# A change to a kernel

A Trainium2 kernel in raw Bass. Each change is traced through the code before it is run; then its result is given, and at the end why.

## The inputs

From the reference program:

~~~python
kernel_name = 'mk_cond_resid_d2_seqx_r4_9ea1a3'
_drawn_inputs = setup_inputs
def setup_inputs(seed: int=0):
    np.random.seed(seed)
    _w = jnp.asarray
    def _rec_inputs():
        import jax
        import jax.numpy as jnp
        _rk = jax.random.key(seed)
        x = -7.109e-05 + 0.9999 * jax.random.normal(jax.random.fold_in(_rk, 1), (8, 256, 1024), jnp.float32)
        _lenS = 256 - jax.random.randint(jax.random.fold_in(_rk, 7), (8,), 0, max(1, 256 // 4) + 1, jnp.int32)
        _lenS2 = 256 - jax.random.randint(jax.random.fold_in(_rk, 8), (8,), 0, max(1, 256 // 4) + 1, jnp.int32)
        itok_B_1_14 = jax.random.randint(jax.random.fold_in(_rk, 11), (8,), 1, 15, jnp.int32)
        itok_B_0_7 = jax.random.randint(jax.random.fold_in(_rk, 12), (8,), 0, 8, jnp.int32)
        return (x, itok_B_1_14, itok_B_0_7)
    x, itok_B_1_14, itok_B_0_7 = _rec_inputs()
    def _L0_cond_setup():
        import jax, jax.numpy as jnp
        import numpy as np
        B, S, D_IN = (8, 512, 1024)
        A, D_OUT = (16, 1024)
        key = jax.random.key(seed)
        k1, k2, k3 = jax.random.split(key, 3)
        x = jax.random.normal(k1, (B, S, D_IN), dtype=jnp.float32)
        weight = jax.random.normal(k2, (A, D_OUT, D_IN), dtype=jnp.float32) * 0.02
        adapter_ids = jax.random.randint(k3, (B,), 0, A, dtype=jnp.int64)
        return {'x': x, 'weight': weight, 'adapter_ids': adapter_ids}
    _L0_cond_all = _L0_cond_setup()
    _L0_cond_in = {k: v for k, v in _L0_cond_all.items() if k in ('weight',)}
    del _L0_cond_all
    def _L1_cond_setup():
        import jax, jax.numpy as jnp
        import numpy as np
        TOP_K = 2
        LANG_BIAS = 5.0
        SCALING = 32.0 / 16.0
        LANGUAGE_PAD_ID = -1
        key = jax.random.key(seed)
        ks = jax.random.split(key, 6)
        B, T, D, O, E, R = (4, 512, 1024, 1024, 8, 16)
        x = jax.random.normal(ks[0], (B, T, D), dtype=jnp.float32)
        language_ids = jax.random.randint(ks[1], (B,), 0, E).astype(jnp.int64)
        W = jax.random.normal(ks[2], (O, D), dtype=jnp.float32) * (1.0 / np.sqrt(D))
        Wr = jax.random.normal(ks[3], (E, D), dtype=jnp.float32) * (1.0 / np.sqrt(D))
        A = jax.random.normal(ks[4], (E, R, D), dtype=jnp.float32) * (1.0 / np.sqrt(D))
        Bm = jax.random.normal(ks[5], (O, R), dtype=jnp.float32) * 0.0
        Bm = jnp.broadcast_to(Bm, (E, O, R)) + jax.random.normal(ks[5], (E, O, R), dtype=jnp.float32) * 0.02
        return {'x': x, 'language_ids': language_ids, 'W': W, 'Wr': Wr, 'A': A, 'B': Bm}
    _L1_cond_all = _L1_cond_setup()
    _L1_cond_in = {k: v for k, v in _L1_cond_all.items() if k in ('W', 'Wr', 'A', 'B')}
    del _L1_cond_all
    return {'x': x, 'itok_B_1_14': itok_B_1_14, 'itok_B_0_7': itok_B_0_7, 'L0_cond_weight': _L0_cond_in['weight'], 'L1_cond_W': _L1_cond_in['W'], 'L1_cond_Wr': _L1_cond_in['Wr'], 'L1_cond_A': _L1_cond_in['A'], 'L1_cond_B': _L1_cond_in['B']}
def setup_inputs(seed=0):
    import zlib
    import numpy as np
    out = dict(_drawn_inputs(seed))
    spreads = {}
    factors = {'L1_cond_Wr': 2.95}
    for name, (base, spread) in spreads.items():
        noise = np.random.default_rng([zlib.crc32(name.encode()), seed]).standard_normal(out[name].shape)
        drawn = base * np.exp(spread * noise) if base else spread * noise
        out[name] = jnp.asarray(drawn.astype(out[name].dtype))
    for name, factor in factors.items():
        out[name] = (out[name] * factor).astype(out[name].dtype)
    return out
~~~

## The kernel

This version passes the check below.

~~~python
from contextlib import ExitStack
import concourse.bass as bass
from concourse import mybir
F32 = mybir.dt.float32
F32R = mybir.dt.float32r
BF16 = mybir.dt.bfloat16
I32 = mybir.dt.int32
U32 = mybir.dt.uint32
ALU = mybir.AluOpType
ACT = mybir.ActivationFunctionType
P = 128
NB = 8
TOK = 256
D = 1024
K = D // P
OT = D // P
NE = 8
R = 16
ER = NE * R
NT = TOK // P
LANG_BIAS = 5.0
OUT_N = [256, 384, 384]
ROW = D + ER + NE
TURN = OUT_N[0]
AR = ER + NE
H = ROW // 2
Q = H // 2
KC = K // 2
HK = KC * P
RING = 6
XP = 4
COLD = 8
WARM = 6
ASIS = 2
STEPS = 9
B11, B21, B22, T1, T2, T3, T4 = range(7)
B12 = T4
PLAIN = 1
A11, A12, A22 = range(3)
S2, S3, S1, S4 = range(4)
A21 = S4
CD, CX, CC, CB = 0, 2, 4, 6
PRODUCTS = ["P1", "P2", "P6", "P7", "P4", "P5", "P3"]
SNAPS = ["s1", "u2", "u3", "p5"]
def diagonal(k):
    at = (ROW - TURN + k * P) if k * P < TURN else (AR + k * P - TURN)
    if at + P <= H:
        return [(0, at, 0, P)]
    if at >= H:
        return [(1, at - H, 0, P)]
    return [(0, at, 0, H - at), (1, 0, H - at, P - H + at)]
def build(nc, xT, adapter_ids, lang_ids, w_adapt, w_res, b_lora, out):
    with ExitStack() as ctx:
        def sb(name, shape, dt=F32):
            return ctx.enter_context(nc.sbuf_tensor(name, shape, dt))
        def sb_two(name, shape, dt, other, other_shape, other_dt):
            at = (nc.sbuf_base + 31) // 32 * 32
            first = sb(name, shape, dt)
            return first, nc.alloc_sbuf_tensor_at(other, other_shape, other_dt, offset=at)
        def sem(name):
            return ctx.enter_context(nc.semaphore(name))
        w_at, w_hl, w_raw = [], [], []
        for i in range(7):
            w_at.append((nc.sbuf_base + 31) // 32 * 32)
            both = sb_two(f"w_hl{i}", [P, KC, 2, H], F32R, f"w_raw{i}", [P, KC, 2, H], F32)
            w_hl.append(both[0])
            w_raw.append(both[1])
        b_hl, b_raw = sb_two("b_hl", [P, 2, D], F32R, "b_raw", [P, 2, D], F32)
        a_hl, a_raw = sb_two("a_hl", [P, RING, 2, HK], F32R, "a_raw", [P, RING, 2, HK], F32)
        early_hl, early_raw = zip(*((nc.alloc_sbuf_tensor_at(f"early_hl{i}", [P, 4, 2, HK], F32R, offset=at),
                                     nc.alloc_sbuf_tensor_at(f"early_raw{i}", [P, 4, 2, HK], F32, offset=at))
                                    for i, at in enumerate(w_at[T1:T4])))
        x_hl, s_hl = sb_two("x_hl", [P, K, 2, TOK], F32R, "s_hl", [P, 4, 2, KC, P], F32R)
        x_raw = sb("x_raw", [P, K, TOK])
        y_hl = sb("y_hl", [P, 3, 2, KC, P], F32R)
        out_sb = sb("out_sb", [P, NT, ROW])
        ident = sb("ident", [P, P])
        iota8 = sb("iota8", [P, NE])
        lang_sb = sb("lang_sb", [P, NB], I32)
        bias = sb("bias", [P, NB * NE])
        logits = sb("logits", [P, NE])
        top = sb("top", [P, 8])
        top_at = sb("top_at", [P, 8], U32)
        spare = sb("spare", [P, 1])
        e2 = sb("e2", [P, 1])
        half = sb("half", [P, 1])
        p1 = sb("p1", [P, 1])
        p2 = sb("p2", [P, 1])
        g1 = sb("g1", [P, NE])
        g2 = sb("g2", [P, NE])
        gate = sb("gate", [P, NE])
        hgT_hl = sb("hgT_hl", [P, NT, 2, P], F32R)
        ps = ctx.enter_context(nc.psum_tensor("ps", [P, 8, 512], F32))
        lang_in = sem("lang_in")
        x_in = [sem(f"x_in{i}") for i in range(XP)]
        a_in = [sem(f"a_in{i}") for i in range(RING)]
        first_in = [sem(f"first_in{i}") for i in range(2)]
        early_in = [sem(f"early_in{i}") for i in range(2 * OT - RING)]
        w_in = [sem(f"w_in{k}") for k in range(K)]
        b_in = sem("b_in")
        zeros_set = sem("zeros_set")
        consts = sem("consts")
        bias_done = sem("bias_done")
        w_diag = sem("w_diag")
        w_high = sem("w_high")
        w_split = sem("w_split")
        b_high = sem("b_high")
        b_split = sem("b_split")
        t_sum = [sem(f"t_sum{i}") for i in range(4)]
        t_high = [sem(f"t_high{i}") for i in range(4)]
        t_split = [sem(f"t_split{i}") for i in range(4)]
        x_high = sem("x_high")
        x_split = sem("x_split")
        a_high = sem("a_high")
        a_split = sem("a_split")
        half_done = sem("half_done")
        y_part = sem("y_part")
        y_sum = sem("y_sum")
        y_high = sem("y_high")
        y_split = sem("y_split")
        a21_high = sem("a21_high")
        a21_split = sem("a21_split")
        b12_used = sem("b12_used")
        a21_used = sem("a21_used")
        h_done = sem("h_done")
        s_sum = sem("s_sum")
        s_high = sem("s_high")
        s_split = sem("s_split")
        product = sem("product")
        snap = sem("snap")
        hg_sum = sem("hg_sum")
        step = sem("step")
        exp_done = sem("exp_done")
        hg_done = sem("hg_done")
        hgT_done = sem("hgT_done")
        hgT_high = sem("hgT_high")
        hgT_split = sem("hgT_split")
        lora_done = sem("lora_done")
        evac_plain = sem("evac_plain")
        evac = sem("evac")
        stored = [sem(f"stored{t}") for t in range(NT)]
        def products_by(b, name, run):
            return (b - PLAIN) * 14 + PRODUCTS.index(name) * 2 + run + 1
        def snaps_by(b, name, run):
            return (b - PLAIN) * 8 + SNAPS.index(name) * 2 + run + 1
        def wait_evac(engine, b, piece):
            if 0 <= b < PLAIN:
                engine.wait_ge(evac_plain, b * 8 + piece + 1)
            elif b >= PLAIN:
                engine.wait_ge(evac, (b - PLAIN) * 8 + piece + 1)
        def banks(b):
            return [at + run for at in ((CC, CX, CB, CD) if b < PLAIN else (CD, CB, CC, CX)) for run in range(2)]
        def wait_bank(engine, b, bank):
            if b >= 0:
                wait_evac(engine, b, banks(b).index(bank))
        def stage1_bank(o):
            return (CD, CD + 1, CB, CB + 1)[o % 4]
        def h_bank(b, t):
            return banks(b)[4 * t]
        def result(b, piece):
            skip = AR if piece % 4 == 0 else 0
            return banks(b)[piece], slice(skip, Q), piece // 4, slice((piece % 4) * Q + skip, (piece % 4 + 1) * Q)
        def ring(b, m):
            return m if b == 0 else RING + (b - 1) * 2 * OT + m
        def half_row(b, m, tensors, early):
            if b == 0 and m >= RING:
                return early[(m - RING) // 4][:, (m - RING) % 4]
            return tensors[:, ring(b, m) % RING]
        def plain_operand(k, side):
            return ((B11, B12) if k < KC else (B21, B22))[side]
        def y_of(side, t):
            return x_raw[:, side * KC:(side + 1) * KC, t * P:(t + 1) * P]
        def diagonals(k):
            return sum(len(diagonal(j)) for j in range(k + 1))
        def splits(k):
            return k + 1 if k < KC else 2 * (k + 1) - KC
        def half_of(op, h):
            return 1 - h if op == T4 else h
        def load_first_x(engine, i):
            ks = slice(i * K // XP, (i + 1) * K // XP)
            engine.dma_start(x_raw[:, ks, :], xT[0, :, ks, :]).then_inc(x_in[i], 16)
        S_AT = {S1: (1, 1), S2: (0, 0), S3: (0, 1), S4: (1, 0)}
        block = ctx.enter_context(nc.Block())
        @block.sync
        def _(sp):
            def adapter(b):
                return sp.value_load(adapter_ids[0:1, bass.ds(b, 1)], min_val=0, max_val=w_adapt.shape[0] - 1)
            def load_x(b):
                if b == 1:
                    sp.wait_ge(a21_split, 1)
                    sp.wait_ge(b12_used, 1)
                else:
                    sp.wait_ge(s_split, (b - PLAIN) * 4)
                for i in range(XP):
                    ks = slice(i * K // XP, (i + 1) * K // XP)
                    sp.dma_start(x_raw[:, ks, :], xT[b, :, ks, :]).then_inc(x_in[i], 16)
            def load_a(b, a_id, m):
                g = ring(b, m)
                if b == 0 and m >= RING:
                    landed = early_in[m - RING]
                else:
                    landed = a_in[g % RING]
                    if g >= 2 * RING:
                        sp.wait_ge(half_done, g - 2 * RING + 2 * OT + 1)
                    elif g >= RING:
                        sp.wait_ge(half_done, g - RING + 1)
                at = slice(m % 2 * HK, (m % 2 + 1) * HK)
                sp.dma_start(half_row(b, m, a_raw, early_raw)[:, 1, :], w_adapt[a_id, m // 2, :, at]).then_inc(landed, 16)
            def load_half(to, k, side, landed):
                if side == 0:
                    sp.dma_start(to, w_res[k, :, TURN:TURN + H]).then_inc(landed, 16)
                else:
                    sp.dma_start(to[:, 0:ROW - TURN - H], w_res[k, :, TURN + H:ROW]).then_inc(landed, 16)
                    sp.dma_start(to[:, ROW - TURN - H:H], w_res[k, :, 0:TURN]).then_inc(landed, 16)
            def load_w(k):
                for side in range(2):
                    load_half(w_raw[plain_operand(k, side)][:, k % KC, 1, :], k, side, w_in[k])
            def load_b():
                sp.dma_start(b_raw[:, 1, 0:D - TURN], b_lora[:, TURN:D]).then_inc(b_in, 16)
                sp.dma_start(b_raw[:, 1, D - TURN:D], b_lora[:, 0:TURN]).then_inc(b_in, 16)
            def store(b, t, part):
                rows = slice(t * P, (t + 1) * P)
                if part == 0:
                    wait_evac(sp, b, 4 * t + 3)
                    sp.dma_start(out[b, rows, TURN:D], out_sb[:, t, AR:AR + D - TURN]).then_inc(stored[t], 16)
                else:
                    sp.dma_start(out[b, rows, 0:TURN], out_sb[:, t, ROW - TURN:ROW]).then_inc(stored[t], 16)
            a_id = adapter(0)
            for i in range(2):
                at = slice(i * HK // 2, (i + 1) * HK // 2)
                sp.dma_start(a_raw[:, 0, 1, at], w_adapt[a_id, 0, :, at]).then_inc(first_in[i], 16)
            for i in range(XP // 2, XP):
                load_first_x(sp, i)
            for m in range(1, 10):
                load_a(0, a_id, m)
            sp.dma_start(lang_sb[:], lang_ids).then_inc(lang_in, 16)
            for m in range(10, 2 * OT, 2):
                load_w((m - 10) // 2)
                load_a(0, a_id, m)
                load_a(0, a_id, m + 1)
            for k in range(3, K):
                load_w(k)
            a_id = adapter(1)
            load_b()
            for m in range(RING):
                load_a(1, a_id, m)
            load_x(1)
            a_next = adapter(2)
            for b in range(1, NB):
                for m in range(RING, 2 * OT):
                    load_a(b, a_id, m)
                    at = m - RING
                    if at in (0, 2, 4, 6):
                        store(b - 1, at // 4, at // 2 % 2)
                if b + 1 < NB:
                    a_id = a_next
                    for m in range(RING):
                        load_a(b + 1, a_id, m)
                    load_x(b + 1)
                    if b + 2 < NB:
                        a_next = adapter(b + 2)
            for t in range(NT):
                store(NB - 1, t, 0)
                store(NB - 1, t, 1)
            for t in range(NT):
                sp.wait_ge(stored[t], 32 * NB)
        @block.gpsimd
        def _(pool):
            iota_be = out_sb[:, 1, 0:NB * NE]
            nc.gpsimd.memset(ident[:], 0.0).then_inc(consts, 1)
            pool.wait_ge(consts, 1)
            nc.gpsimd.affine_select(out=ident[:], in_=ident[:], compare_op=ALU.not_equal, fill=1.0, base=0,
                                    pattern=[[-1, P]], channel_multiplier=1).then_inc(consts, 1)
            nc.gpsimd.iota(iota8[:], pattern=[[1, NE]], base=0, channel_multiplier=0,
                           allow_small_or_imprecise_dtypes=True).then_inc(consts, 1)
            nc.gpsimd.iota(iota_be, pattern=[[0, NB], [1, NE]], base=0, channel_multiplier=0,
                           allow_small_or_imprecise_dtypes=True).then_inc(consts, 1)
            pool.wait_ge(consts, 4)
            for k in range(K):
                pool.wait_ge(w_in[k], 48)
                for side, at, first, n in diagonal(k):
                    to = w_raw[plain_operand(k, side)][:, k % KC, 1, at:at + n]
                    nc.gpsimd.tensor_tensor(to, to, ident[:, first:first + n], ALU.add).then_inc(w_diag, 1)
        @block.scalar
        def _(act):
            def high_x(b, i):
                act.wait_ge(x_in[i], 16 * b + 16)
                if b == 1:
                    act.wait_ge(half_done, b * 2 * OT)
                    if i == A21:
                        act.wait_ge(a21_used, 1)
                elif b > 0:
                    act.wait_ge(product, products_by(b - 1, {S2: "P6", S3: "P7", S1: "P5", S4: "P3"}[i], 1))
                ks = slice(i * K // XP, (i + 1) * K // XP)
                nc.scalar.copy(x_hl[:, ks, 0, :], x_raw[:, ks, :]).then_inc(x_high, 1)
            def high_a(b, m):
                if b == 0 and m >= RING:
                    act.wait_ge(early_in[m - RING], 16)
                else:
                    g = ring(b, m)
                    act.wait_ge(a_in[g % RING], 16 * (g // RING + (0 if g % RING == 0 else 1)))
                nc.scalar.copy(half_row(b, m, a_hl, early_hl)[:, 0, :],
                               half_row(b, m, a_raw, early_raw)[:, 1, :]).then_inc(a_high, 1)
            def high_y(b, o):
                act.wait_ge(y_sum, b * OT + o + 1)
                if o < KC:
                    nc.scalar.copy(y_hl[:, A11, 0, o, :], x_raw[:, o, 0:P]).then_inc(y_high, 1)
                else:
                    nc.scalar.copy(y_hl[:, A12:A22 + 1, 0, o - KC, :],
                                   x_raw[:, o, :].rearrange("p (t n) -> p t n", t=NT)).then_inc(y_high, 1)
            def high_w(k):
                act.wait_ge(w_in[k], 48)
                act.wait_ge(w_diag, diagonals(k))
                for op in ((B11,) if k < KC else (B21, B22)):
                    nc.scalar.copy(w_hl[op][:, k % KC, 0, :], w_raw[op][:, k % KC, 1, :]).then_inc(w_high, 1)
            def high_b():
                act.wait_ge(b_in, 32)
                nc.scalar.copy(b_hl[:, 0, :], b_raw[:, 1, :]).then_inc(b_high, 1)
            def high_t(op, k):
                act.wait_ge(t_sum[op - T1], k + 1)
                if op == T4:
                    act.wait_ge(b12_used, 1)
                    act.wait_ge(t_sum[T1 - T1], k + 1)
                    act.wait_ge(t_sum[T3 - T1], k + 1)
                nc.scalar.copy(w_hl[op][:, k, half_of(op, 0), :],
                               w_raw[op][:, k, half_of(op, 1), :]).then_inc(t_high[op - T1], 1)
            def high_a21(b):
                act.wait_ge(half_done, (b + 1) * 2 * OT)
                act.wait_ge(y_sum, (b + 1) * OT)
                nc.scalar.copy(s_hl[:, A21, 0], y_of(0, 1)).then_inc(a21_high, 1)
            def high_s(b, s):
                act.wait_ge(s_sum, (b - PLAIN) * 4 + {S1: 1, S3: 2, S2: 3, S4: 4}[s])
                nc.scalar.copy(s_hl[:, s, 0], y_of(*S_AT[s])).then_inc(s_high, 1)
            def snapshot(b, name, run):
                after, bank, t, col = {"s1": ("P1", CX, 0, 0), "u2": ("P6", CX, 0, H),
                                       "u3": ("P7", CX, 1, 0), "p5": ("P5", CB, 1, H)}[name]
                act.wait_ge(product, products_by(b, after, run))
                act.wait_ge(stored[t], 32 * b)
                col += run * Q
                nc.scalar.copy(out_sb[:, t, col:col + Q], ps[:, bank + run, 0:Q]).then_inc(snap, 1)
            def weight_of_second(b, t):
                act.wait_ge(step, STEPS * (b * NT + t) + 2)
                nc.scalar.activation(e2[:], top[:, 0:1], ACT.Exp, bias=top[:, 1:2],
                                     scale=-1.0).then_inc(exp_done, 1)
            def high_hgT(b, t):
                act.wait_ge(hgT_done, b * NT + t + 1)
                nc.scalar.copy(hgT_hl[:, t, 0, :], ps[:, h_bank(b, t), Q:Q + P]).then_inc(hgT_high, 1)
            def plain_result(b, piece):
                bank, cols, t, to = result(b, piece)
                if b > 0:
                    act.wait_ge(stored[t], 32 * b)
                act.wait_ge(lora_done, b * 8 + piece + 1)
                nc.scalar.copy(out_sb[:, t, to], ps[:, bank, cols]).then_inc(evac_plain, 1)
            def stage1(b):
                for o in range(OT):
                    if b == 0:
                        for m in (2 * o + RING + 2, 2 * o + RING + 3):
                            if m < 2 * OT:
                                high_a(b, m)
                        high_y(b, o)
                        if o >= 2:
                            high_w(o - 2)
                        continue
                    m = 2 * o + 4
                    if RING <= m < 2 * OT:
                        high_a(b, m)
                    high_y(b, o)
                    if RING <= m < 2 * OT:
                        high_a(b, m + 1)
                    if b == PLAIN:
                        high_t(T3 if o < KC else T2, o % KC)
                        if o >= KC:
                            high_t(T4, o - KC)
            def stage2_first():
                high_a21(0)
                for k in range(OT - 2, K):
                    high_w(k)
                high_b()
                for i in range(XP - 1):
                    high_x(1, i)
                for m in range(RING):
                    high_a(1, m)
                high_x(1, XP - 1)
                weight_of_second(0, 0)
                high_hgT(0, 0)
                weight_of_second(0, 1)
                for piece in range(2):
                    plain_result(0, piece)
                high_hgT(0, 1)
                for piece in range(2, 8):
                    plain_result(0, piece)
            def stage2(b):
                more = b + 1 < NB
                snapshot(b, "s1", 0)
                snapshot(b, "s1", 1)
                for s in (S2, S3, S1, S4):
                    high_s(b, s)
                if b == PLAIN:
                    for k in range(KC):
                        high_t(T1, k)
                snapshot(b, "u2", 0)
                weight_of_second(b, 0)
                snapshot(b, "u2", 1)
                if more:
                    high_a(b + 1, 0)
                    high_a(b + 1, 1)
                snapshot(b, "u3", 0)
                if more:
                    high_a(b + 1, 2)
                    high_a(b + 1, 3)
                snapshot(b, "u3", 1)
                high_hgT(b, 0)
                if more:
                    high_x(b + 1, S2)
                    high_x(b + 1, S3)
                weight_of_second(b, 1)
                if more:
                    high_a(b + 1, 4)
                    high_a(b + 1, 5)
                snapshot(b, "p5", 0)
                snapshot(b, "p5", 1)
                if more:
                    high_x(b + 1, S1)
                high_hgT(b, 1)
                if more:
                    high_x(b + 1, S4)
            for i in range(XP // 2):
                load_first_x(act, i)
            for i in range(XP):
                high_x(0, i)
            for m in range(ASIS, RING + 2):
                high_a(0, m)
            for b in range(NB):
                stage1(b)
                if b == 0:
                    stage2_first()
                else:
                    stage2(b)
        @block.vector
        def _(dve):
            def low(to, raw, high):
                return nc.vector.tensor_tensor(to, raw, high.bitcast(F32), ALU.subtract)
            def low_x(b, i):
                ks = slice(i * K // XP, (i + 1) * K // XP)
                dve.wait_ge(x_high, b * XP + i + 1)
                low(x_hl[:, ks, 1, :], x_raw[:, ks, :], x_hl[:, ks, 0, :]).then_inc(x_split, 1)
            def low_a(b, m):
                dve.wait_ge(a_high, b * 2 * OT + m + 1 - ASIS)
                hl = half_row(b, m, a_hl, early_hl)
                low(hl[:, 1, :], half_row(b, m, a_raw, early_raw)[:, 1, :], hl[:, 0, :]).then_inc(a_split, 1)
            def sum_y(b, o):
                dve.wait_ge(half_done, b * 2 * OT + 2 * o + 2)
                if b == 0 and o == 0:
                    dve.wait_ge(x_split, XP)
                y = x_raw[:, o, :]
                if b <= PLAIN:
                    nc.vector.tensor_tensor(y, ps[:, stage1_bank(o), 0:TOK], y, ALU.add).then_inc(y_sum, 1)
                else:
                    nc.vector.tensor_tensor(y, ps[:, stage1_bank(o), 0:TOK], y, ALU.add).then_inc(y_part, 1)
                    dve.wait_ge(y_part, (b - PLAIN - 1) * OT + o + 1)
                    nc.vector.tensor_tensor(y, ps[:, stage1_bank(o), TOK:2 * TOK], y, ALU.add).then_inc(y_sum, 1)
            def low_y(b, o):
                dve.wait_ge(y_high, b * OT + o + 1)
                if o < KC:
                    low(y_hl[:, A11, 1, o, :], x_raw[:, o, 0:P], y_hl[:, A11, 0, o, :]).then_inc(y_split, 1)
                else:
                    low(y_hl[:, A12:A22 + 1, 1, o - KC, :], x_raw[:, o, :].rearrange("p (t n) -> p t n", t=NT),
                        y_hl[:, A12:A22 + 1, 0, o - KC, :]).then_inc(y_split, 1)
            def low_w(k):
                for op in ((B11,) if k < KC else (B21, B22)):
                    dve.wait_ge(w_high, splits(k) - (op == B21))
                    if op == B11:
                        dve.wait_ge(t_sum[T1 - T1], k + 1)
                    elif op == B21:
                        dve.wait_ge(t_sum[T4 - T1], k - KC + 1)
                    else:
                        dve.wait_ge(t_sum[T2 - T1], k - KC + 1)
                        dve.wait_ge(t_sum[T3 - T1], k - KC + 1)
                    low(w_hl[op][:, k % KC, 1, :], w_raw[op][:, k % KC, 1, :],
                        w_hl[op][:, k % KC, 0, :]).then_inc(w_split, 1)
            def sum_t1(k):
                dve.wait_ge(half_done, RING + min(k + 2, 4))
                dve.wait_ge(w_diag, diagonals(k))
                nc.vector.tensor_tensor(w_raw[T1][:, k, 1, :], w_raw[B12][:, k, 1, :], w_raw[B11][:, k, 1, :],
                                        ALU.subtract).then_inc(t_sum[T1 - T1], 1)
            def sums_t(k):
                dve.wait_ge(half_done, 2 * OT)
                dve.wait_ge(w_diag, diagonals(k + KC))
                b12, b21, b22, t1, t2, t3 = (w_raw[op][:, k, 1, :] for op in (B12, B21, B22, T1, T2, T3))
                nc.vector.tensor_tensor(t3, b22, b12, ALU.subtract).then_inc(t_sum[T3 - T1], 1)
                dve.wait_ge(t_sum[T1 - T1], k + 1)
                nc.vector.tensor_tensor(t2, b22, t1, ALU.subtract).then_inc(t_sum[T2 - T1], 1)
                dve.wait_ge(t_sum[T2 - T1], k + 1)
                nc.vector.tensor_tensor(w_raw[T4][:, k, half_of(T4, 1), :], b21, t2,
                                        ALU.subtract).then_inc(t_sum[T4 - T1], 1)
            def low_b():
                dve.wait_ge(b_high, 1)
                low(b_hl[:, 1, :], b_raw[:, 1, :], b_hl[:, 0, :]).then_inc(b_split, 1)
            def low_t(op, k):
                dve.wait_ge(t_high[op - T1], k + 1)
                if op == T1:
                    dve.wait_ge(t_sum[T2 - T1], k + 1)
                if op == T2:
                    dve.wait_ge(t_sum[T4 - T1], k + 1)
                low(w_hl[op][:, k, half_of(op, 1), :], w_raw[op][:, k, half_of(op, 1), :],
                    w_hl[op][:, k, half_of(op, 0), :]).then_inc(t_split[op - T1], 1)
            def low_a21(b):
                dve.wait_ge(a21_high, b + 1)
                low(s_hl[:, A21, 1], y_of(0, 1), s_hl[:, A21, 0]).then_inc(a21_split, 1)
            def sums_of_y(b):
                a11, a12, a21, a22 = y_of(0, 0), y_of(1, 0), y_of(0, 1), y_of(1, 1)
                n = (b - PLAIN) * 4
                dve.wait_ge(y_split, (b + 1) * OT)
                nc.vector.tensor_tensor(a22, a21, a22, ALU.add).then_inc(s_sum, 1)
                dve.wait_ge(s_sum, n + 1)
                nc.vector.tensor_tensor(a21, a11, a21, ALU.subtract).then_inc(s_sum, 1)
                dve.wait_ge(s_sum, n + 2)
                nc.vector.tensor_tensor(a11, a22, a11, ALU.subtract).then_inc(s_sum, 1)
                dve.wait_ge(s_sum, n + 3)
                nc.vector.tensor_tensor(a12, a12, a11, ALU.subtract).then_inc(s_sum, 1)
            def low_s(b, s):
                dve.wait_ge(s_high, (b - PLAIN) * 4 + s + 1)
                low(s_hl[:, s, 1], y_of(*S_AT[s]), s_hl[:, s, 0]).then_inc(s_split, 1)
            def gates(b, t):
                base = STEPS * (b * NT + t)
                bank = h_bank(b, t)
                if b < PLAIN:
                    dve.wait_ge(h_done, t + 1)
                    h = ps[:, bank, 0:AR]
                else:
                    name, before = (("s1", "P2"), ("u3", "P4"))[t]
                    dve.wait_ge(snap, snaps_by(b, name, 0))
                    dve.wait_ge(product, products_by(b, before, 0))
                    h = out_sb[:, t, 0:AR]
                    nc.vector.tensor_tensor(h, ps[:, bank, 0:AR], h, ALU.add).then_inc(hg_sum, 1)
                    dve.wait_ge(hg_sum, (b - PLAIN) * NT + t + 1)
                nc.vector.tensor_tensor(logits[:], h[:, ER:AR], bias[:, b * NE:(b + 1) * NE],
                                        ALU.add).then_inc(step, 1)
                dve.wait_ge(step, base + 1)
                nc.vector.memset(spare[:], 0.0)
                nc.vector.max(top[:], logits[:]).then_inc(step, 1)
                dve.wait_ge(step, base + 2)
                nc.vector.memset(spare[:], 0.0)
                nc.vector.max_index(top_at[:], top[:], logits[:]).then_inc(step, 1)
                dve.wait_ge(exp_done, b * NT + t + 1)
                nc.vector.tensor_scalar(half[:], e2[:], 1.0, 0.5, ALU.add, ALU.mult).then_inc(step, 1)
                dve.wait_ge(step, base + 4)
                nc.vector.reciprocal(p1[:], half[:]).then_inc(step, 1)
                dve.wait_ge(step, base + 5)
                nc.vector.tensor_tensor(p2[:], p1[:], e2[:], ALU.mult).then_inc(step, 1)
                nc.vector.scalar_tensor_tensor(out=g1[:], in0=iota8[:], scalar=top_at[:, 0:1],
                                               in1=p1[:].to_broadcast([P, NE]), op0=ALU.is_equal,
                                               op1=ALU.mult).then_inc(step, 1)
                dve.wait_ge(step, base + 6)
                nc.vector.scalar_tensor_tensor(out=g2[:], in0=iota8[:], scalar=top_at[:, 1:2],
                                               in1=p2[:].to_broadcast([P, NE]), op0=ALU.is_equal,
                                               op1=ALU.mult).then_inc(step, 1)
                dve.wait_ge(step, base + 8)
                nc.vector.tensor_tensor(gate[:], g1[:], g2[:], ALU.add).then_inc(step, 1)
                dve.wait_ge(step, base + 9)
                nc.vector.tensor_tensor(out_sb[:, t, 0:ER].rearrange("p (e r) -> p e r", e=NE),
                                        h[:, 0:ER].rearrange("p (e r) -> p e r", e=NE),
                                        gate[:].rearrange("p (e r) -> p e r", r=1).to_broadcast([P, NE, R]),
                                        ALU.mult).then_inc(hg_done, 1)
            def low_hgT(b, t):
                dve.wait_ge(hgT_high, b * NT + t + 1)
                low(hgT_hl[:, t, 1, :], ps[:, h_bank(b, t), Q:Q + P], hgT_hl[:, t, 0, :]).then_inc(hgT_split, 1)
            def finish(b, piece):
                bank, cols, t, to = result(b, piece)
                dve.wait_ge(lora_done, b * 8 + piece + 1)
                nc.vector.tensor_tensor(out_sb[:, t, to], ps[:, bank, cols], out_sb[:, t, to],
                                        ALU.add).then_inc(evac, 1)
            def language_bias():
                dve.wait_ge(consts, 4)
                dve.wait_ge(lang_in, 16)
                nc.vector.tensor_tensor(bias[:].rearrange("p (b e) -> p b e", b=NB),
                                        out_sb[:, 1, 0:NB * NE].rearrange("p (b e) -> p b e", b=NB),
                                        lang_sb[:].rearrange("p (b e) -> p b e", e=1).to_broadcast([P, NB, NE]),
                                        ALU.is_equal).then_inc(bias_done, 1)
                dve.wait_ge(bias_done, 1)
                nc.vector.tensor_scalar(bias[:], bias[:], LANG_BIAS, None, ALU.mult).then_inc(bias_done, 1)
                dve.wait_ge(bias_done, 2)
            def stage1(b):
                for o in range(OT):
                    if b == 0:
                        for m in (2 * o + RING + 2, 2 * o + RING + 3):
                            if m < 2 * OT:
                                low_a(b, m)
                    sum_y(b, o)
                    if b > 0:
                        for m in (2 * o + 4, 2 * o + 5):
                            if RING <= m < 2 * OT:
                                low_a(b, m)
                    low_y(b, o)
                    if b == 0 and o == 2:
                        language_bias()
                    if b == 0 and o >= KC - 1 and o < 2 * KC - 1:
                        sum_t1(o - KC + 1)
                        low_w(o - KC + 1)
                    if b == PLAIN:
                        low_t(T3 if o < KC else T2, o % KC)
            def stage2_first():
                sums_t(0)
                low_w(KC)
                low_a21(0)
                for k in range(1, KC):
                    sums_t(k)
                    low_w(k + KC)
                low_b()
                for i in range(XP - 1):
                    low_x(1, i)
                gates(0, 0)
                low_a(1, 0)
                low_a(1, 1)
                low_hgT(0, 0)
                gates(0, 1)
                low_x(1, XP - 1)
                low_a(1, 2)
                low_hgT(0, 1)
                for m in range(3, RING):
                    low_a(1, m)
            def stage2(b):
                more = b + 1 < NB
                sums_of_y(b)
                for s in (S2, S3, S1, S4):
                    low_s(b, s)
                if b == PLAIN:
                    for k in range(KC):
                        low_t(T4, k)
                gates(b, 0)
                if b == PLAIN:
                    for k in range(KC):
                        low_t(T1, k)
                if more:
                    for m in range(4):
                        low_a(b + 1, m)
                low_hgT(b, 0)
                if more:
                    low_x(b + 1, S2)
                    low_x(b + 1, S3)
                gates(b, 1)
                if more:
                    low_a(b + 1, 4)
                    low_a(b + 1, 5)
                    low_x(b + 1, S1)
                low_hgT(b, 1)
                finish(b, 0)
                if more:
                    low_x(b + 1, S4)
                for piece in range(1, 8):
                    finish(b, piece)
            nc.vector.memset(out_sb[:, 0, 0:TOK], 0.0).then_inc(zeros_set, 1)
            for i in range(XP):
                low_x(0, i)
            for m in range(ASIS, RING + 2):
                low_a(0, m)
            for b in range(NB):
                stage1(b)
                if b == 0:
                    stage2_first()
                else:
                    stage2(b)
        @block.tensor
        def _(pe):
            def stage1(b):
                for o in range(OT):
                    bank = ps[:, stage1_bank(o), :]
                    if o >= 4:
                        pe.wait_ge(y_sum, b * OT + o - 3)
                    else:
                        wait_bank(pe, b - 1, stage1_bank(o))
                    for k in range(K):
                        m = 2 * o + k // KC
                        if b == 0 and o == 0:
                            if k < KC and k % 2 == 0:
                                pe.wait_ge(first_in[k // 2], 16)
                            elif k == KC:
                                pe.wait_ge(a_in[1], 16)
                            if k % (K // XP) == 0:
                                pe.wait_ge(x_in[k // (K // XP)], 16)
                            last = nc.tensor.matmul(bank[:, 0:TOK], a_raw[:, m, 1, k % KC * P:(k % KC + 1) * P],
                                                    x_raw[:, k, :], start=(k == 0), stop=(k == K - 1))
                            if k % KC == KC - 1:
                                last.then_inc(half_done, 1)
                            continue
                        if k % KC == 0:
                            pe.wait_ge(a_split, b * 2 * OT + m + 1 - ASIS)
                        if o == (1 if b == 0 else 0) and k % (K // XP) == 0:
                            pe.wait_ge(x_split, b * XP + k // (K // XP) + 1)
                        ko = slice(k % KC * P, (k % KC + 1) * P)
                        hl = half_row(b, m, a_hl, early_hl)
                        a_h, a_l = hl[:, 0, ko], hl[:, 1, ko]
                        if b <= PLAIN:
                            nc.tensor.matmul(bank[:, 0:TOK], a_h, x_hl[:, k, 0, :], start=(k == 0), stop=False)
                            nc.tensor.matmul(bank[:, 0:TOK], a_h, x_hl[:, k, 1, :], start=False, stop=False)
                        else:
                            nc.tensor.matmul(bank, a_h, x_hl[:, k, :, :].rearrange("p h n -> p (h n)"),
                                             start=(k == 0), stop=False)
                        last = nc.tensor.matmul(bank[:, 0:TOK], a_l, x_hl[:, k, 0, :], start=False, stop=(k == K - 1))
                        if k % KC == KC - 1:
                            last.then_inc(half_done, 1)
            def plain(k, y, into, sides, start, stop):
                for i, (yy, h) in enumerate(((y[:, 0, k % KC, :], 0), (y[:, 0, k % KC, :], 1), (y[:, 1, k % KC, :], 0))):
                    for bank, side in zip(into, sides):
                        op = plain_operand(k, side)
                        for run in range(2):
                            last = nc.tensor.matmul(ps[:, bank + run, 0:Q], yy,
                                                    w_hl[op][:, k % KC, h, run * Q:(run + 1) * Q],
                                                    start=(start and i == 0), stop=(stop and i == 2))
                return last
            def turn(b, t):
                pe.wait_ge(hg_done, b * NT + t + 1)
                nc.tensor.matmul(ps[:, h_bank(b, t), Q:Q + P], out_sb[:, t, 0:ER], ident[:], start=False, stop=True,
                                 is_transpose=True, skip_group_check=True).then_inc(hgT_done, 1)
            def lora(b, t):
                pe.wait_ge(hgT_split, b * NT + t + 1)
                if b == 0:
                    pe.wait_ge(b_split, 1)
                for piece in range(4 * t, 4 * t + 4):
                    if b >= PLAIN and piece in (6, 7):
                        pe.wait_ge(snap, snaps_by(b, "u3", piece - 6))
                    bank, cols, _, to = result(b, piece)
                    at = slice(to.start - AR, to.stop - AR)
                    for i, (g, h) in enumerate(((0, 0), (0, 1), (1, 0))):
                        last = nc.tensor.matmul(ps[:, bank, cols], hgT_hl[:, t, g, :], b_hl[:, h, at],
                                                start=False, stop=(i == 2), skip_group_check=True)
                    last.then_inc(lora_done, 1)
            def stage2_first():
                pe.wait_ge(y_sum, OT - 2)
                for k in range(KC):
                    pe.wait_ge(y_split, k + 1)
                    pe.wait_ge(w_split, splits(k))
                    plain(k, y_hl[:, A11], (CC,), (0,), k == 0, False)
                    for t, bank in ((0, CX), (1, CD)):
                        for run in range(2):
                            last = nc.tensor.matmul(ps[:, bank + run, 0:Q], x_raw[:, k, t * P:(t + 1) * P],
                                                    w_raw[B12][:, k, 1, run * Q:(run + 1) * Q],
                                                    start=(k == 0), stop=False)
                last.then_inc(b12_used, 1)
                pe.wait_ge(a21_split, 1)
                pe.wait_ge(y_sum, OT)
                for k in range(KC):
                    last = plain(k, s_hl[:, A21], (CB,), (0,), k == 0, False)
                last.then_inc(a21_used, 1)
                for k in range(KC, K):
                    pe.wait_ge(y_split, k + 1)
                    pe.wait_ge(w_split, splits(k))
                    last = plain(k, y_hl[:, A12], (CC, CX), (0, 1), False, k == K - 1)
                last.then_inc(h_done, 1)
                for k in range(KC, K):
                    last = plain(k, y_hl[:, A22], (CB,), (0,), False, k == K - 1)
                last.then_inc(h_done, 1)
                for k in range(KC, K):
                    plain(k, y_hl[:, A22], (CD,), (1,), False, k == K - 1)
                    if k == KC:
                        turn(0, 0)
                    elif k == K - 2:
                        lora(0, 0)
                        turn(0, 1)
                lora(0, 1)
            def multiply(y, op, bank, run, start):
                for k in range(KC):
                    for i, (yl, h) in enumerate(((0, 0), (0, 1), (1, 0))):
                        last = nc.tensor.matmul(ps[:, bank + run, 0:Q], y[:, yl, k, :],
                                                w_hl[op][:, k, half_of(op, h), run * Q:(run + 1) * Q],
                                                start=(start and k == 0 and i == 0), stop=(k == KC - 1 and i == 2),
                                                skip_group_check=True)
                last.then_inc(product, 1)
            def stage2(b):
                n = (b - PLAIN) * 4
                pe.wait_ge(y_split, b * OT + KC)
                for run in range(2):
                    wait_bank(pe, b - 1, CX + run)
                    multiply(y_hl[:, A11], B11, CX, run, True)
                pe.wait_ge(y_split, (b + 1) * OT)
                for run in range(2):
                    multiply(y_hl[:, A12], B21, CD, run, True)
                pe.wait_ge(s_split, n + 1)
                if b == PLAIN:
                    pe.wait_ge(t_split[T2 - T1], KC)
                for run in range(2):
                    pe.wait_ge(snap, snaps_by(b, "s1", run))
                    multiply(s_hl[:, S2], T2, CX, run, False)
                pe.wait_ge(s_split, n + 2)
                if b == PLAIN:
                    pe.wait_ge(t_split[T3 - T1], KC)
                for run in range(2):
                    pe.wait_ge(snap, snaps_by(b, "u2", run))
                    multiply(s_hl[:, S3], T3, CX, run, False)
                turn(b, 0)
                if b == PLAIN:
                    pe.wait_ge(t_split[T4 - T1], KC)
                for run in range(2):
                    wait_bank(pe, b - 1, CC + run)
                    multiply(y_hl[:, A22], T4, CC, run, True)
                pe.wait_ge(s_split, n + 3)
                if b == PLAIN:
                    pe.wait_ge(t_split[T1 - T1], KC)
                for run in range(2):
                    wait_bank(pe, b - 1, CB + run)
                    multiply(s_hl[:, S1], T1, CB, run, True)
                pe.wait_ge(s_split, n + 4)
                for run in range(2):
                    pe.wait_ge(snap, snaps_by(b, "p5", run))
                    multiply(s_hl[:, S4], B22, CB, run, False)
                    if run == 0:
                        turn(b, 1)
                lora(b, 0)
                lora(b, 1)
            pe.wait_ge(zeros_set, 1)
            zeros = out_sb[:, 0, 0:TOK].bitcast(BF16)
            for _ in range(COLD + WARM):
                nc.tensor.matmul(ps[:, CX, :], zeros[:, 0:P], zeros, start=True, stop=True)
            for b in range(NB):
                stage1(b)
                if b == 0:
                    stage2_first()
                else:
                    stage2(b)
def kernel(x, itok_B_1_14, itok_B_0_7, L0_cond_weight, L1_cond_W, L1_cond_Wr, L1_cond_A, L1_cond_B):
    import numpy as np
    import concourse.bacc as bacc
    from concourse.bass_utils import run_bass_kernel_spmd
    x, weight, W, Wr, A, B = (np.asarray(a) for a in (x, L0_cond_weight, L1_cond_W, L1_cond_Wr, L1_cond_A, L1_cond_B))
    n_adapters = weight.shape[0]
    xT = x.transpose(0, 2, 1).reshape(NB, K, P, TOK).transpose(0, 2, 1, 3)
    w_adapt = weight.reshape(n_adapters, OT, P, K, P).transpose(0, 1, 4, 3, 2).reshape(n_adapters, OT, P, K * P)
    WT = W.T
    cut = OUT_N[0]
    w_res = np.concatenate([WT[:, :cut], A.reshape(ER, D).T, Wr.T, WT[:, cut:]], axis=1).reshape(K, P, ROW)
    b_lora = B.transpose(0, 2, 1).reshape(ER, D)
    arrays = {
        "xT": xT,
        "adapter_ids": np.asarray(itok_B_1_14).reshape(1, NB),
        "lang_ids": np.broadcast_to(np.asarray(itok_B_0_7), (P, NB)),
        "w_adapt": w_adapt,
        "w_res": w_res,
        "b_lora": b_lora,
    }
    arrays = {name: np.ascontiguousarray(a) for name, a in arrays.items()}
    nc = bacc.Bacc("TRN2", target_bir_lowering=False, num_devices=1)
    aps = [nc.dram_tensor(name, a.shape, mybir.dt.from_np(a.dtype), kind="ExternalInput").ap()
           for name, a in arrays.items()]
    out = nc.dram_tensor("out", (NB, TOK, D), F32, kind="ExternalOutput").ap()
    build(nc, *aps, out)
    got = run_bass_kernel_spmd(nc, [arrays], core_ids=[0])
    return got.results[0]["out"]
~~~

## The check

Each version is built for the chip and then run in the instruction-level simulator with its race detector on. The run must end, and the outputs must be finite and agree with the reference within bounds. A version can fail by a data race, a semaphore race, a deadlock, NaN or inf, wrong values, a read of memory that it has not written, or a refusal by the build. The simulator fills memory that was never written with NaN and refuses most reads of bytes that still belong to an earlier tile. The race detector takes semaphore waits and drains, with what follows from them, as order. Queue order serves between TensorE's matmuls and transposes, except in the row-tile case below; on another engine it does not order a compute instruction's write after an earlier compute instruction's read, whatever the distance. It also counts as data races, when nothing orders them, two engines on one PSUM bank and 32-partition quadrant, reads included; two matmuls from different row tiles of one tiling mode into one bank and quadrant; and two Pool instructions in which different Q7 cores both read or both write the same 16 partitions, the cores being counted from each operand's start partition. A wait on an engine's compute instruction covers its earlier compute instructions. Most reads of SBUF or PSUM bytes last written under another tensor's name are refused, padding included.

## Change 1, to the kernel above

~~~diff
--- before.py
+++ after.py
@@ -31,7 +31,7 @@
 XP = 4
 COLD = 8
 WARM = 6
-ASIS = 2
+ASIS = 4
 STEPS = 9
 B11, B21, B22, T1, T2, T3, T4 = range(7)
 B12 = T4
@@ -671,12 +671,12 @@
                         wait_bank(pe, b - 1, stage1_bank(o))
                     for k in range(K):
                         m = 2 * o + k // KC
-                        if b == 0 and o == 0:
-                            if k < KC and k % 2 == 0:
+                        if b == 0 and m < ASIS:
+                            if m == 0 and k % 2 == 0:
                                 pe.wait_ge(first_in[k // 2], 16)
-                            elif k == KC:
-                                pe.wait_ge(a_in[1], 16)
-                            if k % (K // XP) == 0:
+                            elif m > 0 and k % KC == 0:
+                                pe.wait_ge(a_in[m], 16)
+                            if o == 0 and k % (K // XP) == 0:
                                 pe.wait_ge(x_in[k // (K // XP)], 16)
                             last = nc.tensor.matmul(bank[:, 0:TOK], a_raw[:, m, 1, k % KC * P:(k % KC + 1) * P],
                                                     x_raw[:, k, :], start=(k == 0), stop=(k == K - 1))
@@ -685,7 +685,7 @@
                             continue
                         if k % KC == 0:
                             pe.wait_ge(a_split, b * 2 * OT + m + 1 - ASIS)
-                        if o == (1 if b == 0 else 0) and k % (K // XP) == 0:
+                        if o == (ASIS // 2 if b == 0 else 0) and k % (K // XP) == 0:
                             pe.wait_ge(x_split, b * XP + k // (K // XP) + 1)
                         ko = slice(k % KC * P, (k % KC + 1) * P)
                         hl = half_row(b, m, a_hl, early_hl)
~~~

### Trace

1. The hunks in order.
 - Hunk 1: `ASIS` goes from 2 to 4. It feeds the ranges `range(ASIS, RING + 2)` on ScalarE and VectorE, and the counts on `a_high` and `a_split`.
 - Hunk 2: the PE branch for plain fp32 matmuls becomes `b == 0 and m < ASIS`. It touches `a_raw` slots 0 to 3, `x_raw`, `first_in`, `a_in[1..3]`, `x_in`, `half_done`, and the PSUM banks of o = 0 and o = 1.
 - Hunk 3: the first batch-0 wait on `x_split` moves from o = 1 to o = `ASIS // 2` = 2.

2. Counts for `a_high` and `a_split`. ScalarE runs `high_a(0, m)` for m = 4..7 before stage 1. Inside stage 1 it takes m = 8, 9 at o = 0, and so on to m = 14, 15 at o = 3. That is 12 increments. `low_a(0, 4)` waits for 0 + 4 + 1 - 4 = 1, `low_a(0, 9)` for 6, and `low_a(0, 15)` for 12. `low_a(1, 0)` waits for 16 + 1 - 4 = 13, which is the thirteenth increment. The PE waits with the same formula: o = 2, m = 4 needs `a_split` 1, and b = 1, m = 0 needs 13. At b = 7, m = 15 the wait is 112 + 16 - 4 = 124, and the total is 12 + 7 * 16 = 124. The counts close.

3. Loads of slots 2 and 3. `for m in range(1, 10): load_a(0, a_id, m)` fills `a_raw[:, m, 1, :]` with `.then_inc(landed, 16)` on `a_in[m]` for m = 1..5. The PE now waits `a_in[2]` >= 16 at o = 1, k = 0 and `a_in[3]` >= 16 at k = 4. For m = 1 the condition `m > 0 and k % KC == 0` holds at k = 4, as before. For m = 0 the waits are `first_in[0]` at k = 0 and `first_in[1]` at k = 2. Each weight block is written under the name `a_raw` and landed before it is read.

4. Can a second increment of `a_in[2]` meet the PE's wait? The next load of slot 2 is b = 1, m = 2, with g = 8, and it waits `half_done` >= 3. That value comes from the PE's last matmul of m = 2, after its wait. Slot 3 has g = 9 and waits for 4. ScalarE's later wait for g = 8 is 16 * (1 + 1) = 32, and both increments are needed for it. No semaphore race here, and the reload cannot overwrite the raw weights being read.

5. Operands of the new matmuls. `a_raw[:, m, 1, ...]` is 128 by 128 fp32 and `x_raw[:, k, :]` is 128 by 256 fp32, into `bank[:, 0:TOK]` of bank `CD + 1`. The group starts at k = 0 and ends at k = 7, all in the plain branch, so it is not mixed with float32r pieces. `half_done` still gets one increment at k = 3 and one at k = 7. The shapes and the counter are sound.

6. The moved `x_split` wait. At o = 2, k = 0, 2, 4, 6 the PE waits for 1, 2, 3, 4. The first reads of `x_hl` in batch 0 are now at o = 2, so every read is covered. At o = 1 the PE reads no `x_hl`.

7. At o = 1 the PE reads `x_raw` instead. Who else writes it? `sum_y(0, 0)` on VectorE does, in place:
 `y = x_raw[:, o, :]` and
 `nc.vector.tensor_tensor(y, ps[:, stage1_bank(o), 0:TOK], y, ALU.add).then_inc(y_sum, 1)`.
 With o = 0 it overwrites `x_raw[:, 0, :]`, the x of contraction block k = 0. Its waits are `half_done` >= 0 + 0 + 2 = 2 and `x_split` >= 4. The value 2 of `half_done` is reached at the end of the PE's o = 0 loop, after m = 1. The PE's o = 1, k = 0 matmul, reading `x_raw[:, 0, :]`, comes after that increment.

8. Does any other wait hold `sum_y(0, 0)` behind the o = 1 reads? VectorE first runs `low_x(0, 0..3)`, on `x_high`; ScalarE gives that after `x_in`. Then come `low_a(0, 4..7)` and, at o = 0, `low_a(0, 8)` and `low_a(0, 9)`, on `a_high` up to 6. ScalarE's `high_a` waits on `a_in[4]`, `a_in[5]` and `early_in[0..3]`, all raised by batch-0 DMAs. In `load_a`, g is below RING for m = 4, 5, and the early branch takes no wait, so those loads do not depend on `half_done`. No chain from the PE's o = 1 matmuls reaches VectorE before `sum_y(0, 0)`.

9. Does the PE instead wait for something that puts its read after the write? At o = 1 it waits only `a_in[2]`, `a_in[3]` and, through `wait_bank(pe, -1, ...)`, nothing. The first `y_sum` wait is at o = 4. So the read of `x_raw[:, 0, :]` and its overwrite are ordered in neither direction. The big picture page of the Trainium skill says the engines run in parallel and synchronize only through semaphores.

10. How was this closed before? At o = 1 the old PE read `x_hl`, a separate tensor, and `sum_y(0, 0)` took `x_split` 4 so that the splits had read `x_raw` first. The raw reads ended with o = 0, which `half_done` >= 2 covered. The new raw reads end at `half_done` 4.

11. The next sums. `sum_y(0, 1)` writes `x_raw[:, 1, :]` and waits `half_done` >= 4, which covers all of o = 1. Later sums wait for more. Only block 0 is exposed. PSUM shows no conflict: `sum_y(0, 0)` reads bank `CD` and the PE at o = 1 writes `CD + 1`.

12. Could the run stop earlier by another route? Every new PE wait is met by an unconditional load, so no deadlock appears. In time, VectorE may reach the sum after the PE has read block 0, since it first needs the copies and loads up to m = 9. The values could then be right. The detector takes waits as order rather than the time at which things happened, so the missing edge still counts.

13. Ranking. One fault stands: VectorE's overwrite of `x_raw[:, 0, :]` in `sum_y(0, 0)` against the PE's plain fp32 read at o = 1, k = 0, unordered on every schedule. Wrong values at o = 1 would be only a possible consequence. The expected first failure is a data race on `x_raw`.

Verdict before the run: it fails with a data race (chance of passing: 3 in 100).

### Result

The version failed with a data race.

~~~text
RaceCondition: Single-core race (core 0)
WRITE(x_raw) without proper synchronization with prior op READ(x_raw) which is PE instruction #23, but this WRITE is only synchronized with PE instructions through #22.
Prior Instruction I-3388 :  PE Matmult wait:S[a_in2]>=16 out=[dt.float32@ps_set+512:[[4096, 128], [1, 256]]] in=[dt.float32@x_raw_set:[[2048, 128], [1, 256]], dt.float32@a_raw_57_set+2560:[[6144, 128], [1, 128]]] start_tensor_calc=True stop_tensor_calc=False tile_size=(128, 128) tile_position=(0, 0) 
Current Instruction I-1948 : DVE TensorTensor wait:S[x_split]>=4 out=[dt.float32@x_raw_set:[[2048, 128], [1, 256]]] in=[dt.float32@ps_set:[[4096, 128], [1, 256]], dt.float32@x_raw_set:[[2048, 128], [1, 256]]] op=AluOpType.add  update:S[y_sum]++1
~~~

## Trying a fix

Steps 7 to 10 found this fault: PE #23 is the first matmul of o = 1, and `half_done` >= 2 orders the DVE write only through #22. A repair must make `sum_y(0, 0)` wait for all `ASIS` raw halves; its own wait is the place.

~~~diff
--- before.py
+++ after.py
@@ -450,5 +450,5 @@
                 low(hl[:, 1, :], half_row(b, m, a_raw, early_raw)[:, 1, :], hl[:, 0, :]).then_inc(a_split, 1)
             def sum_y(b, o):
-                dve.wait_ge(half_done, b * 2 * OT + 2 * o + 2)
+                dve.wait_ge(half_done, max(b * 2 * OT + 2 * o + 2, ASIS))
                 if b == 0 and o == 0:
                     dve.wait_ge(x_split, XP)
~~~

The wait becomes 4 for o = 0 and stays as it was for every other sum. PE raises 4 only after both raw rows of o = 1, so block 0 is overwritten last. Those rows need DMAs alone, so no cycle forms, and no semaphore count changes. Ring reloads already wait for 3 and 4. The remaining risk is a second fault hidden by the first, which the counts do not suggest. Chance of passing: 95 in 100.

The patched version passed the check.

The run confirms that, for the check, the fault is cured and the change's other hunks hold together; the patched version was not run on a chip. The try's "must make `sum_y(0, 0)` wait for all `ASIS` raw halves" asks too much: block 0 is read at k = 0, in half 2, so `half_done` >= 3 would do. The wait gives up the overlap of this sum with the second half of o = 1.

## Why change 1 failed

The deciding rule is in the message: the write must be synchronized with the prior read. The Trainium skill's big picture page calls unsynced concurrent access a real hazard. Before the change, the raw reads ended with o = 0, inside the old wait, and o = 1 read the separate `x_hl`. A chip could feed y into the o = 1 product if the PE lagged; not run.

The trace in hindsight. The trace reached the real cause, and steps 7 to 9 decided it. Recounted and holding: 12 batch-0 increments of `a_high`, waits of 1, 13 and 124, `a_in[2]` at 32 for g = 8, `half_done` thresholds 3 and 4 for the slot reloads, and `half_done` >= 4 in `sum_y(0, 1)`. The pass of the patched version bears out steps 2 to 6 for the check: counts, slot reloads and the moved `x_split` wait. Step 12's remark that the values could come out right stays untested.

To carry over. When a matmul is moved from a split copy back to the raw tensor, find every in-place overwrite of that raw tensor and check that its waits, with what follows from them, cover the last of the new reads of the bytes it overwrites, not just the reads that were there before.
